# A change to a kernel

A Trainium2 kernel in raw Bass. Each change is traced through the code before it is run; then its result is given, and at the end why.

## The inputs

From the reference program:

~~~python
kernel_name = 'mk_gnn_resnorm_d2_gnn_r8_7d9b43'
_drawn_inputs = setup_inputs
def setup_inputs(seed: int=0):
    np.random.seed(seed)
    _w = jnp.asarray
    def _rec_inputs():
        import jax
        import jax.numpy as jnp
        _gk = jax.random.key(seed)
        x = 0.0001712 + 1 * jax.random.normal(jax.random.fold_in(_gk, 1), (12500, 16), jnp.float32)
        src = jax.random.randint(jax.random.fold_in(_gk, 2), (400000,), 0, 12500, jnp.int32)
        dst = jax.random.randint(jax.random.fold_in(_gk, 3), (400000,), 0, 12500, jnp.int32)
        _o = jnp.argsort(dst, stable=True)
        src = src[_o]
        dst = dst[_o]
        return (x, src, dst)
    x, src, dst = _rec_inputs()
    def _L0_gnn_setup():
        import jax, jax.numpy as jnp
        import numpy as np
        STALK_DIM = 16
        N_NODES = 6250
        N_EDGES = 50000
        HIDDEN = 64
        key = jax.random.key(seed)
        k1, k2, k3, k4 = jax.random.split(key, 4)
        d = STALK_DIM
        x = jax.random.normal(k1, (N_NODES, d), dtype=jnp.float32)
        edge_index = jax.random.randint(k2, (2, N_EDGES), 0, N_NODES, dtype=jnp.int64)
        W1 = jax.random.normal(k3, (HIDDEN, 2 * d), dtype=jnp.float32) * (1.0 / np.sqrt(2 * d))
        b1 = jnp.zeros((HIDDEN,), dtype=jnp.float32)
        W2 = jax.random.normal(k4, (d, HIDDEN), dtype=jnp.float32) * (1.0 / np.sqrt(HIDDEN))
        b2 = jnp.zeros((d,), dtype=jnp.float32)
        return {'x': x, 'edge_index': edge_index, 'W1': W1, 'b1': b1, 'W2': W2, 'b2': b2}
    _L0_gnn_all = _L0_gnn_setup()
    _L0_gnn_in = {k: v for k, v in _L0_gnn_all.items() if k in ('W1', 'b1', 'W2', 'b2')}
    del _L0_gnn_all
    def _L1_gnn_setup():
        import jax, jax.numpy as jnp
        import numpy as np
        key = jax.random.key(seed)
        k1, k2, k3, k4 = jax.random.split(key, 4)
        N, E, D = (12500, 400000, 16)
        x = jax.random.normal(k1, (N, D), dtype=jnp.float32)
        edge_index = jax.random.randint(k2, (2, E), 0, N, dtype=jnp.int64)
        s = 1.0 / np.sqrt(D)
        W1 = jax.random.normal(k3, (D, 16), dtype=jnp.float32) * s
        b1 = jnp.zeros((16,), dtype=jnp.float32)
        W2 = jax.random.normal(k4, (16, 16), dtype=jnp.float32) * s
        b2 = jnp.zeros((16,), dtype=jnp.float32)
        return {'x': x, 'edge_index': edge_index, 'W1': W1, 'b1': b1, 'W2': W2, 'b2': b2}
    _L1_gnn_all = _L1_gnn_setup()
    _L1_gnn_in = {k: v for k, v in _L1_gnn_all.items() if k in ('W1', 'b1', 'W2', 'b2')}
    del _L1_gnn_all
    return {'x': x, 'src': src, 'dst': dst, 'L0_gnn_W1': _L0_gnn_in['W1'], 'L0_gnn_b1': _L0_gnn_in['b1'], 'L0_gnn_W2': _L0_gnn_in['W2'], 'L0_gnn_b2': _L0_gnn_in['b2'], 'L1_gnn_W1': _L1_gnn_in['W1'], 'L1_gnn_b1': _L1_gnn_in['b1'], 'L1_gnn_W2': _L1_gnn_in['W2'], 'L1_gnn_b2': _L1_gnn_in['b2']}
def setup_inputs(seed=0):
    import zlib
    import numpy as np
    out = dict(_drawn_inputs(seed))
    spreads = {'L0_gnn_b1': (0.0, 0.8),
     'L0_gnn_b2': (0.0, 0.53),
     'L1_gnn_b1': (0.0, 0.1),
     'L1_gnn_b2': (0.0, 0.1)}
    factors = {}
    for name, (base, spread) in spreads.items():
        noise = np.random.default_rng([zlib.crc32(name.encode()), seed]).standard_normal(out[name].shape)
        drawn = base * np.exp(spread * noise) if base else spread * noise
        out[name] = jnp.asarray(drawn.astype(out[name].dtype))
    for name, factor in factors.items():
        out[name] = (out[name] * factor).astype(out[name].dtype)
    return out
~~~

## The kernel

This version passes the check below. Parts that the changes do not touch are left out, as marked.

~~~python
import numpy as np
import concourse.bass as bass
import concourse.mybir as mybir
from contextlib import ExitStack
def ceil_div(a, b):
    return -(-a // b)
def gnn_kernel(nc, x, src, dst, mlp_w1, mlp_b1, mlp_w2, mlp_b2, gcn_w1, gcn_b1, gcn_w2, gcn_b2, out):
    F32, I32, BF16, F16 = mybir.dt.float32, mybir.dt.int32, mybir.dt.bfloat16, mybir.dt.float16
    ALU, ACT, AX = mybir.AluOpType, mybir.ActivationFunctionType, mybir.AxisListType
    P = 128
    N, D = x.shape
    E = src.shape[0]
    HID = mlp_w1.shape[0]
    EP = E // P
    T = 25
    GROUPS = EP // T
    SLOTS = 4
    STEP = T * SLOTS
    ITERS = GROUPS // SLOTS
    TP = 8
    TD = T - TP
    QUAD, QUADS, PAIRS = 4, TP // 4, TP // 2
    CHUNK = EP // 25
    assert EP * P == E and GROUPS * T == EP and ITERS * SLOTS + 1 == GROUPS
    assert 2 * HID == P and 2 * D == 32 and EP % 25 == 0
    BANKS = 2
    BATCH = 5
    BATCHES = T // BATCH
    BANK = 512
    SUBS = ceil_div(T, BANK // P)
    PARTS = [range(j * T // SUBS, (j + 1) * T // SUBS) for j in range(SUBS)]
    assert all(len(c) * P <= BANK for c in PARTS)
    NB = ceil_div(N, P)
    PER = P // D
    NG = ceil_div(NB, PER)
    NBP = NG * PER
    NPAD = NB * P
    TAIL = N - (NB - 1) * P
    KT = PER
    NQ = NBP // KT
    R = D + 1
    COPIES = BATCH
    SKIP = 1 << 14
    FAR = 1 << 20
    assert SKIP >= NPAD and FAR >= E
    LN_EPS, DEG_MIN, NORM_MIN = 1e-5, 1e-5, 1e-24
    ctx = ExitStack()
    with ctx:
        ctx.enter_context(nc.allow_non_contiguous_dma(reason="small transposed weights"))
        def sb(name, shape, dt=F32):
            return ctx.enter_context(nc.sbuf_tensor(name, shape, dt))
        def sem(name):
            return ctx.enter_context(nc.semaphore(name))
        def sems(name):
            return [sem(f"{name}{k}") for k in range(SLOTS)]
        def dram(name, shape):
            return nc.dram_tensor(name, shape, F32, kind="Internal").ap()
# ... lines 58 to 61 left out
        src_sums = [dram(f"src_sum{c}", [NPAD, D]) for c in range(COPIES)]
# ... lines 63 to 72 left out
        HOT_WORDS = QUADS * KT * QUAD * P // 2
        early = sb("early", [P, HOT_WORDS])
        hot = early[:, :].bitcast(BF16).rearrange("p (q c e) -> p q c e", q=QUADS, c=KT)
        zeros = early[:, 0:CHUNK * R]
        iota_lo = early[:, CHUNK * R + 1:CHUNK * R + 1 + P * T // 2].bitcast(BF16).rearrange("p (j t) -> p j t", t=T)
        assert CHUNK * R + 1 + P * T // 2 <= HOT_WORDS
        low_row = sb("low_row", [P, QUAD * P], F16)
        parts = sb("parts", [P, KT, 3, NQ * R], BF16)
        picked_sb = sb("picked_sb", [P, 2 * NQ * R])
        ident_h = sb("ident_h", [P, P], F16)
        slot_id = sb("slot_id", [P, KT])
        high_id = sb("high_id", [P, NQ], F16)
        iota_f = sb("iota_f", [P, P])
        ident = sb("ident", [P, P])
        before = sb("before", [P, P])
# ... lines 88 to 97 left out
        gcn_b = [sb(f"gcn_b{l}", [P, D]) for l in (1, 2)]
        WORDS = 2 * EP + T * P + T * NB + 64
        shared = sb("shared", [P, WORDS])
        half = shared[:, :].bitcast(BF16)
        lohi = [[half[:, (2 * e + h) * EP:(2 * e + h + 1) * EP] for h in range(2)] for e in range(2)]
        hot_at = 4 * EP
        hot_lo = [half[:, hot_at + e * P * T:hot_at + (e + 1) * P * T].rearrange("p (j t) -> p j t", t=T)
                  for e in range(2)]
        hot_at += 2 * P * T
        hot_hi = [half[:, hot_at + e * NB * T:hot_at + (e + 1) * NB * T].rearrange("p (j t) -> p j t", t=T)
                  for e in range(2)]
        split_i = shared[:, 2 * EP:3 * EP].bitcast(I32)
        same = shared[:, 0:T * P].bitcast(BF16).rearrange("p (b t e) -> p b t e", b=2, e=P)
        at = T * P
        pairs = []
# ... lines 113 to 120 left out
        PW = (0, R, R + D, R + 2 * D)
# ... lines 122 to 138 left out
        xsd = sb("xsd", [P, SLOTS, T, 2 * R])
        first_tab = sb("first_tab", [P, R])
        xd_in = sb("xd_in", [P, SLOTS, T, R])
        rows = xd_in[:, :, :, :].rearrange("p k t c -> p (k t c)")[:, 0:SLOTS * T * D].rearrange(
            "p (k t c) -> p k t c", k=SLOTS, t=T)
        xt = sb("xt", [2 * D, BANK])
        hid = sb("hid", [P, BANK])
        node_x = sb("node_x", [P, NBP, D])
        node_tab = sb("node_tab", [P, NBP, R + 1])
        node_t = node_tab[:, :, :].rearrange("p h c -> p (h c)")[:, 0:NBP * D].rearrange("p (h c) -> p h c", c=D)
        agg = sb("agg", [P, NB, D])
        wide_tmp = sb("wide_tmp", [P, NBP * R])
        tmp = wide_tmp[:, 0:NB * D].rearrange("p (h c) -> p h c", c=D)
        node_h = sb("node_h", [P, NBP, D])
        cnt = sb("cnt", [P, 2, NB])
        start = sb("start", [P, NB])
        total = sb("total", [P, NB])
        start_i = sb("start_i", [P, NB], I32)
        end_i = sb("end_i", [P, NB], I32)
        has_in = sb("has_in", [P, NB])
# ... lines 159 to 164 left out
        ps = ctx.enter_context(nc.psum_tensor("ps", [P, 8 * BANK], F32))
        ps_xt = ps[0:2 * D, 0:BANK]
        ps_eq = ps[:, BANK:2 * BANK].rearrange("p (t e) -> p t e", e=P)
        ps_h = ps[:, 2 * BANK:3 * BANK]
        ps_mg = ps[:, 3 * BANK:3 * BANK + T * R].rearrange("p (t c) -> p t c", c=R)
        ps_v = ps[:, 4 * BANK:4 * BANK + T * 2 * D].rearrange("p (t c) -> p t c", c=2 * D)
        ps_low = ps[:, 3 * BANK:4 * BANK]
        ps_pair = [ps[:, (6 + b) * BANK:(7 + b) * BANK] for b in range(BANKS)]
        assert T * R <= BANK and T * 2 * D <= 2 * BANK and 2 * NQ * R <= BANK and QUAD * P == BANK
        ps_cnt = [ps[:, e * BANK:e * BANK + NB] for e in range(2)]
        ps_pre, ps_tot = ps[:, 2 * BANK:2 * BANK + NB], ps[:, 3 * BANK:3 * BANK + NB]
        ps_span = ps[:, 0:NB * D]
        ps_nt = ps[:, 0:NG * P]
        ps_nh = ps[:, 4 * BANK:4 * BANK + NG * P]
        edges_cleared, edges_loaded = sem("edges_cleared"), sem("edges_loaded")
        weights_cleared, weights_loaded = sem("weights_cleared"), sem("weights_loaded")
        node_cleared, node_loaded = sem("node_cleared"), sem("node_loaded")
        zeros_ready, dram_cleared = sem("zeros_ready"), sem("dram_cleared")
        consts_ready, pool_made = sem("consts_ready"), sem("pool_made")
        hot_ready, hot_free, counted = sem("hot_ready"), sem("hot_free"), sem("counted")
        prefix_in, prefix_out = sem("prefix_in"), sem("prefix_out")
        sqrt_in, sqrt_out = sem("sqrt_in"), sem("sqrt_out")
        table_ready = [sem(f"table_ready{l}") for l in range(3)]
        table_stored = [sem(f"table_stored{l}") for l in range(3)]
        starts_put, first_row = sem("starts_put"), sem("first_row")
        xd_loaded, xd_spread = sems("xd_loaded"), sem("xd_spread")
        idx_ready = [sem(f"idx_ready{l}") for l in range(3)]
# ... lines 192 to 218 left out
        xd_v = xd_rows.rearrange("(p t) c -> p t c", p=P)
# ... lines 220 to 222 left out
        def _(sp):
            sp.wait_ge(edges_cleared, 1)
            sp.dma_start(src_i[:, 0:EP], src_v).then_inc(edges_loaded, 16)
            sp.dma_start(dst_i, dst_v).then_inc(edges_loaded, 16)
            sp.dma_start(prev_last[1:P, :], dst_v[0:P - 1, EP - 1:EP]).then_inc(edges_loaded, 16)
            sp.dma_start(next_first[0:P - 1, :], dst_v[1:P, 0:1]).then_inc(edges_loaded, 16)
            sp.wait_ge(node_cleared, 1)
            sp.dma_start(node_x[:, 0:NB - 1, :], x[0:(NB - 1) * P, :].rearrange(by_lo, l=P)).then_inc(node_loaded, 16)
            sp.dma_start(node_x[0:TAIL, NB - 1, :], x[(NB - 1) * P:N, :]).then_inc(node_loaded, 16)
            sp.wait_ge(table_ready[0], 1)
            sp.dma_start(table0.rearrange(by_lo, l=P), node_tab[:, 0:NB, 0:R]).then_inc(table_stored[0], 16)
            sp.wait_ge(starts_put, 16 * NB)
            for k in range(SLOTS):
                sp.dma_start(xd_in[:, k], xd_v[:, k * T:(k + 1) * T, :]).then_inc(xd_loaded[k], 16)
                sp.sem_inc(sums_stored[0][k], 16)
            def load_rows(i, k):
                sp.wait_ge(xd_spread, i * SLOTS + (k + 1))
                sp.dma_start(xd_in[:, k], xd_v[:, bass.ds(i * STEP + (STEP + k * T), T), :]).then_inc(xd_loaded[k], 16)
            def store_sums(l, i, k):
                sp.wait_ge(sums_ready[l], i * SLOTS + (k + 1))
                sp.dma_start(runsum_v[l][:, bass.ds(i * STEP + k * T, T), :], sums[:, k]).then_inc(sums_stored[l][k], 16)
            with sp.Fori(0, ITERS - 1) as i:
                for k in range(SLOTS):
                    load_rows(i, k)
                    store_sums(0, i, k)
            load_rows(ITERS - 1, 0)
            for k in range(SLOTS):
                store_sums(0, ITERS - 1, k)
            store_sums(0, ITERS, 0)
            sp.wait_ge(merged_ready, GROUPS + 1)
            for b in range(SLOTS):
                sp.wait_ge(scattered[b], 16 * T * (ITERS + (b == 0)))
            for c in range(COPIES):
                sp.dma_start(acc_in[c], src_sums[c].rearrange(by_lo, l=P)).then_inc(acc_loaded, 16)
            for l in (1, 2):
                sp.wait_ge(table_ready[l], 1)
                sp.dma_start(tables[l - 1].rearrange(by_lo, l=P), node_t[:, 0:NB, :]).then_inc(table_stored[l], 16)
                for k in range(SLOTS):
                    sp.sem_inc(sums_stored[l][k], 16)
                with sp.Fori(0, ITERS) as i:
                    for k in range(SLOTS):
                        store_sums(l, i, k)
                store_sums(l, ITERS, 0)
            sp.wait_ge(out_ready, 1)
            sp.dma_start(out[0:(NB - 1) * P, :].rearrange(by_lo, l=P), agg[:, 0:NB - 1, :]).then_inc(out_stored, 16)
            sp.dma_start(out[(NB - 1) * P:N, :], agg[0:TAIL, NB - 1, :]).then_inc(out_stored, 16)
            sp.wait_ge(out_stored, 32)
        @block.gpsimd
        def _(pool):
            pool.memset(ident[:, :], 0.0).then_inc(pool_made, 1)
            pool.memset(before[:, :], 1.0).then_inc(pool_made, 1)
            pool.iota(iota_lo[:, :, :], pattern=[[1, P], [0, T]], base=0, channel_multiplier=0,
                      allow_small_or_imprecise_dtypes=True)
            pool.iota(iota_f[:, :], pattern=[[1, P]], base=0, channel_multiplier=0,
                      allow_small_or_imprecise_dtypes=True)
            pool.iota(slot_id[:, :], pattern=[[P, KT]], base=0, channel_multiplier=1,
                      allow_small_or_imprecise_dtypes=True)
            pool.iota(high_id[:, :], pattern=[[KT * P, NQ]], base=0, channel_multiplier=0,
                      allow_small_or_imprecise_dtypes=True)
            pool.iota(pow_i[:, :], pattern=[[0, 1]], base=127 + 63, channel_multiplier=-1)
            pool.wait_ge(pool_made, 2)
            pool.affine_select(out=ident[:, :], in_=ident[:, :], compare_op=ALU.not_equal, fill=1.0,
                               base=0, pattern=[[-1, P]], channel_multiplier=1)
            pool.affine_select(out=before[:, :], in_=before[:, :], compare_op=ALU.is_gt, fill=0.0,
                               base=0, pattern=[[1, P]], channel_multiplier=-1).then_inc(consts_ready, 1)
            def hold(semaphore, value):
                pool.wait_ge(semaphore, value)
                pool.sem_inc(pool_turn, 1)
            def gather(into, table, index):
                return pool.indirect_dma_start(out=into, out_offset=None, in_=table,
                                               in_offset=bass.IndirectOffsetOnAxis(index, 0))
            pool.wait_ge(table_stored[0], 16)
            pool.wait_ge(dram_cleared, 16 * (EP // CHUNK + COPIES))
            for h in range(NB):
                pool.indirect_dma_start(
                    out=xd_rows, out_offset=bass.IndirectOffsetOnAxis(start_i[:, h:h + 1], 0),
                    in_=node_tab[:, h, 1:R + 1], in_offset=None, bounds_check=E - 1, oob_is_err=False,
                ).then_inc(starts_put, 16)
            gather(first_tab[:, :], table0, first_i[:, :]).then_inc(first_row, 16)
            def gather_sources(k, j):
                for t in range(j * TD // BATCHES, (j + 1) * TD // BATCHES):
                    gather(xsd[:, k, t, 0:R], table0, idx[:, k, t:t + 1]).then_inc(gathered[0][k], 16)
            def scatter_messages(k, j):
                for t in range(j * BATCH, (j + 1) * BATCH):
                    pool.indirect_dma_start(
                        out=src_sums[t % COPIES], out_offset=bass.IndirectOffsetOnAxis(put_i[:, k, t:t + 1], 0),
                        in_=merged[:, k, t, :], in_offset=None, bounds_check=NPAD - 1, oob_is_err=False,
                        compute_op=ALU.add).then_inc(scattered[k], 16)
            LAG = SLOTS - 1
            def scatter_batch(i, b, j):
                if j == 0:
                    hold(merged_ready, i * SLOTS + (b + 2))
                    if b > 0:
                        hold(scattered[b - 1], i * (16 * T) + 16 * T)
                    elif not isinstance(i, int) or i > 0:
                        hold(scattered[SLOTS - 1], i * (16 * T))
                else:
                    hold(scattered[b], i * (16 * T) + 16 * BATCH * j)
                scatter_messages(b, j)
            for k in range(LAG):
                pool.wait_ge(idx_ready[0], k + 1)
                for j in range(BATCHES):
                    gather_sources(k, j)
            def gather_and_scatter(i, k, b_i, b):
                hold(idx_ready[0], i * SLOTS + (k + 1))
                for j in range(BATCHES):
                    gather_sources(k, j)
                    scatter_batch(b_i, b, j)
# ... lines 331 to 339 left out
            def gather_ends(l):
                for k in range(SLOTS):
                    pool.wait_ge(sums_stored[l][k], 16 * (ITERS + 1 + (k == 0)))
                for h in range(NB):
                    gather(agg[:, h, :], runsums[l], end_i[:, h:h + 1]).then_inc(ends_got[l], 16)
            gather_ends(0)
            for l in (1, 2):
                pool.wait_ge(table_stored[l], 16)
                def gather_rows(i, k):
                    hold(idx_ready[l], i * SLOTS + (k + 1))
                    for t in range(TD):
                        gather(rows[:, k, t, :], tables[l - 1], idx[:, k, t:t + 1]).then_inc(gathered[l][k], 16)
# ... lines 352 to 357 left out
        def _(act):
            act.wait_ge(weights_cleared, 1)
            w1_t = mlp_w1.rearrange("o f -> f o")
            w2_t = mlp_w2.rearrange("o f -> f o")
            n = 0
            for to, of in (
# ... lines 364 to 369 left out
                *((gcn_w[l][b * D:(b + 1) * D, b * D:(b + 1) * D], w)
                  for l, w in enumerate((gcn_w1, gcn_w2)) for b in range(PER)),
            ):
                act.dma_start(to, of).then_inc(weights_loaded, 16)
                n += 1
            assert n == 11 + 2 * PER
            act.wait_ge(zeros_ready, 1)
            for c in range(0, EP, CHUNK):
                act.dma_start(xd_v[:, c:c + CHUNK, :], zeros.rearrange("p (t c) -> p t c", c=R)).then_inc(dram_cleared, 16)
            for c in range(COPIES):
                act.dma_start(src_sums[c].rearrange("(p h) c -> p (h c)", p=P), zeros[:, 0:NB * D]).then_inc(dram_cleared, 16)
            def root(n):
                act.wait_ge(sqrt_in, n)
                act.activation(st[1][:, :], st[0][:, :], ACT.Sqrt).then_inc(sqrt_out, 1)
            root(1)
            root(2)
            act.wait_ge(weights_loaded, 16 * (11 + 2 * PER))
            def copy_low(l, n):
                act.wait_ge(low_ready[l], n)
                act.activation(low_row[:, :], ps_low, ACT.Copy).then_inc(low_copied[l], 1)
            def turn(g, second, first):
                for j, cols in enumerate(PARTS):
                    w = len(cols) * P
                    act.wait_ge(xt_ready, g * SUBS + (j + 1))
                    act.activation(xt[:, 0:w], ps_xt[:, 0:w], ACT.Copy).then_inc(xt_copied, 1)
                    if j == 1 and second:
                        copy_low(0, g * QUADS + 2 * QUADS)
                    if j == SUBS - 1 and first:
                        copy_low(0, g * QUADS + (2 * QUADS + 1))
                    act.wait_ge(h_ready, g * SUBS + (j + 1))
                    act.activation(hid[:, 0:w], ps_h[:, 0:w], ACT.Relu, bias=b1c[:, :]).then_inc(h_done, 1)
            for n in range(QUADS + 1):
                copy_low(0, n + 1)
# ... lines 403 to 407 left out
            for l in (1, 2):
                act.wait_ge(nt_ready, l)
                for c in range(0, NG * P, BANK):
                    e = min(c + BANK, NG * P)
                    last = act.activation(node_xt[:, c:e], ps_nt[:, c:e], ACT.Copy)
                last.then_inc(nt_copied, 1)
                with act.Fori(0, GROUPS * QUADS + 1) as n:
                    copy_low(l, n + 1)
                act.wait_ge(tanh_in, l)
                act.activation(node_h[:, 0:NB, :], agg[:, :, :], ACT.Tanh).then_inc(tanh_out, 1)
            root(4)
        @block.tensor
        def _(pe):
            pe.wait_ge(zeros_ready, 1)
            for e in range(2):
                nc.tensor.matmul(ps_cnt[e], zeros[:, 0:P], zeros[:, 0:NB], start=True, stop=False)
            with pe.Fori(0, GROUPS) as i:
                for e in range(2):
                    pe.wait_ge(hot_ready, i * 2 + (e + 1))
                    for t in range(T):
                        last = nc.tensor.matmul(ps_cnt[e], hot_lo[e][:, :, t], hot_hi[e][:, :, t], start=False, stop=False)
                    last.then_inc(hot_free, 1)
            for e in range(2):
                last = nc.tensor.matmul(ps_cnt[e], zeros[:, 0:P], zeros[:, 0:NB], start=False, stop=True)
            last.then_inc(counted, 1)
            pe.wait_ge(consts_ready, 1)
            pe.wait_ge(prefix_in, 1)
            nc.tensor.matmul(ps_pre, before[:, :], cnt[:, 1, :], start=True, stop=True)
            nc.tensor.matmul(ps_tot, ones[:, :], cnt[:, 1, :], start=True, stop=True).then_inc(prefix_out, 1)
            pe.wait_ge(weights_loaded, 16 * (11 + 2 * PER))
            def spread_low(l, k, q):
                for u in range(QUAD):
                    t = TD + q * QUAD + u
                    last = nc.tensor.matmul(ps_low[:, u * P:(u + 1) * P], low_s[:, k, t:t + 1].to_broadcast([P, P]),
                                            ident_h[:, :], start=True, stop=True)
                last.then_inc(low_ready[l], 1)
            def gather_column(l, w, u, bank):
                q, c0, at = u // QUAD, u % QUAD * P, u % 2 * NQ * w
                for c in range(KT):
                    for part in range(3):
                        last = nc.tensor.matmul(ps_pair[bank][:, at:at + NQ * w], hot[:, q, c, c0:c0 + P],
                                                parts[:, c, part, 0:NQ * w],
                                                start=c == part == 0, stop=c == KT - 1 and part == 2)
                if u % 2:
                    last.then_inc(pair_ready[l], 1)
            def count(i, k, per, more):
                return i * (SLOTS * per) + (k * per + more)
            def merge(i, k):
                pe.wait_ge(msgs_ready, count(i, k, 1, 1))
                for t in range(T):
                    for part in range(3):
                        w = R if part == 0 else D
                        last = nc.tensor.matmul(ps_mg[:, t, 0:w], same[:, k % 2, t, :], msg_parts[:, t, PW[part]:PW[part] + w],
                                                start=part == 0, stop=part == 2)
                last.then_inc(merge_ready, 1)
            def turn(i, k, merges=True, nexts=2):
                s = k % SLOTS
                columns = {0: (0,), 1: (1,), 2: (2,), 3: (3,), 4: (4, 5), 5: (6,), 6: (7,)}
# ... lines 466 to 468 left out
                def reflections(j):
                    pe.wait_ge(h_done, count(i, k, SUBS, j + 1))
                    if j == 0:
                        pe.wait_ge(v_free, count(i, k, 1, 1))
                    for u, t in enumerate(PARTS[j]):
                        last = nc.tensor.matmul(ps_v[:, t, :], hid[:, u * P:(u + 1) * P], w2c[:, :], start=True, stop=True)
                    if j == SUBS - 1:
                        last.then_inc(v_ready, 1)
                for j, cols in enumerate(PARTS):
# ... lines 478 to 503 left out
                    w = len(cols) * P
                    nc.tensor.matmul(ps_h[:, 0:w], w1c[:, :], xt[:, 0:w], start=True, stop=True).then_inc(h_ready, 1)
                reflections(SUBS - 1)
                pe.wait_ge(same_ready, count(i, k, SUBS, SUBS))
                if merges:
                    if nexts > 1:
                        pe.wait_ge(low_copied[0], count(i, k, QUADS, 2 * QUADS + 1))
                    else:
                        pe.wait_ge(low_copied[0], GROUPS * QUADS)
                    merge(i, k - 1)
            pe.wait_ge(parts_ready[0], 1)
# ... lines 515 to 533 left out
            def spans(l):
                pe.wait_ge(span_in[l], 1)
                flat = tmp[:, :, :].rearrange("p h c -> p (h c)")
                for c in range(0, NB * D, BANK):
                    e = min(c + BANK, NB * D)
                    last = nc.tensor.matmul(ps_span[:, c:e], last_lo[:, :], flat[:, c:e], start=True, stop=True)
                last.then_inc(span_out[l], 1)
            spans(0)
            for l in (1, 2):
# ... lines 543 to 552 left out
                def gather_group(i, k):
                    for q in range(QUADS):
                        pe.wait_ge(slot_hot[l], count(i, k, QUADS, q + 1))
                        if q == QUADS - 1:
                            pe.wait_ge(idx_ready[l], count(i, k, 1, 2))
                            spread_low(l, (k + 1) % SLOTS, 0)
                        else:
                            spread_low(l, k, q + 1)
                        for u in range(q * QUAD, (q + 1) * QUAD):
                            if u % 2 == 0:
                                pe.wait_ge(pair_free[l], count(i, k, PAIRS, u // 2 + 1))
                            gather_column(l, D, u, u // 2 % BANKS)
# ... lines 565 to 570 left out
                gather_group(ITERS, 0)
                pe.wait_ge(low_copied[l], GROUPS * QUADS + 1)
                spans(l)
        @block.vector
        def _(dve):
# ... lines 576 to 578 left out
            def step(ins):
                done[0] += 1
                ins.then_inc(dve_done, 1)
                dve.wait_ge(dve_done, base[0] + done[0])
            v.memset(prev_last[:, :], -1)
            v.memset(src_i[:, EP:], 0)
# ... lines 585 to 591 left out
            v.memset(node_x[:, :, :], 0.0).then_inc(node_cleared, 1)
            v.memset(zeros, 0.0).then_inc(zeros_ready, 1)
            v.memset(ones[:, :], 1.0)
            v.memset(node_tab[:, :, :], 0.0)
            step(v.memset(node_h[:, :, :], 0.0))
            dve.wait_ge(consts_ready, 1)
            v.tensor_copy(ident_h[:, :], ident[:, :])
            step(v.tensor_scalar(pow2_i[:, :], pow_i[:, :], 23, None, ALU.logical_shift_left))
# ... lines 600 to 606 left out
            v.tensor_tensor(keep[:, 1:EP], dst_i[:, 1:EP], dst_i[:, 0:EP - 1], ALU.is_equal)
            v.tensor_tensor(keep[:, 0:1], dst_i[:, 0:1], prev_last[:, :], ALU.is_equal)
            v.tensor_tensor(runs_on[:, :], dst_i[:, EP - 1:EP], next_first[:, :], ALU.is_equal)
            v.tensor_copy(first_i[:, :], dst_i[:, 0:1])
            v.tensor_scalar(last_lohi_i[:, 0:1], dst_i[:, EP - 1:EP], P - 1, None, ALU.bitwise_and)
            step(v.tensor_scalar(last_lohi_i[:, 1:2], dst_i[:, EP - 1:EP], P.bit_length() - 1, None, ALU.arith_shift_right))
            step(v.tensor_copy(last_lohi[:, :], last_lohi_i[:, :]))
            v.tensor_scalar(last_lo[:, :], iota_f[:, :], last_lohi[:, 0:1], None, ALU.is_equal)
            step(v.tensor_scalar(last_hi[:, :], iota_f[:, 0:NB], last_lohi[:, 1:2], None, ALU.is_equal))
            def one_hots(e, col):
                lo = lohi[e][0][:, bass.ds(col, T)].unsqueeze(1)
                hi = lohi[e][1][:, bass.ds(col, T)].unsqueeze(1)
                v.tensor_tensor(hot_lo[e], lo.to_broadcast([P, P, T]), iota_lo, ALU.is_equal)
                v.tensor_tensor(hot_hi[e], hi.to_broadcast([P, NB, T]), iota_lo[:, 0:NB, :], ALU.is_equal).then_inc(hot_ready, 1)
            for e in range(2):
                one_hots(e, 0)
            with dve.Fori(1, GROUPS) as i:
                for e in range(2):
                    dve.wait_ge(hot_free, i * 2 + (e - 1))
                    one_hots(e, i * T)
            dve.wait_ge(counted, 1)
            for e in range(2):
                last = v.tensor_copy(cnt[:, e, :], ps_cnt[e])
            step(last)
            def rsqrt(n, to, arg):
                dve.wait_ge(sqrt_out, n)
                step(v.reciprocal(st[2][:, :], st[1][:, :]))
                step(v.tensor_tensor(st[3][:, :], st[2][:, :], st[2][:, :], ALU.mult))
                step(v.tensor_tensor(st[3][:, :], st[3][:, :], arg, ALU.mult))
                step(v.tensor_scalar(st[3][:, :], st[3][:, :], -0.5, 1.5, ALU.mult, ALU.add))
                step(v.tensor_tensor(to, st[2][:, :], st[3][:, :], ALU.mult))
            step(v.tensor_tensor(st[0][:, :], cnt[:, 0, :], cnt[:, 1, :], ALU.add))
            v.tensor_scalar(st[0][:, :], st[0][:, :], DEG_MIN, None, ALU.max).then_inc(sqrt_in, 1)
            dve.wait_ge(sqrt_in, 1)
            rsqrt(1, dis[:, :], st[0][:, :])
            v.tensor_scalar(st[0][:, :], cnt[:, 1, :], 1.0, None, ALU.add).then_inc(sqrt_in, 1)
            dve.wait_ge(sqrt_in, 2)
            rsqrt(2, dinv[:, :], st[0][:, :])
            v.tensor_scalar(has_in[:, :], cnt[:, 1, :], 0.0, None, ALU.is_gt).then_inc(prefix_in, 1)
            dve.wait_ge(prefix_out, 1)
            step(v.tensor_copy(st[0][:, :], ps_tot))
# ... lines 648 to 657 left out
            v.tensor_copy(node_tab[:, 0:NB, R:R + 1], dis[:, :].unsqueeze(2))
            v.tensor_copy(node_tab[:, 0:NB, 0:1], dis[:, :].unsqueeze(2)).then_inc(table_ready[0], 1)
            step(v.tensor_scalar(split_i, src_i[:, 0:EP], KT * P - 1, None, ALU.bitwise_and))
            step(v.tensor_copy(low_h[:, 0:EP], split_i))
            step(v.tensor_tensor(high_h[:, 0:EP], src_i[:, 0:EP], split_i, ALU.subtract))
            def split_table(l, table, w):
# ... lines 664 to 674 left out
                dve.wait_ge(parts_ready[l], 1)
            def stage(l, k, col):
                if l == 0:
                    v.tensor_copy(src_f[:, k, :], src_i[:, bass.ds(col, T)])
                v.tensor_copy(keep_s[:, k, :], keep[:, bass.ds(col, T)])
                v.tensor_copy(low_s[:, k, :], low_h[:, bass.ds(col, T)])
                step(v.tensor_copy(high_s[:, k, :], high_h[:, bass.ds(col, T)]))
                v.tensor_tensor(high_hot[:, k, :, :], high_s[:, k, TD:].unsqueeze(2).to_broadcast([P, TP, NQ]),
                                high_id[:, :].unsqueeze(1).to_broadcast([P, TP, NQ]), ALU.is_equal)
                v.tensor_copy(idx[:, k, :], src_i[:, bass.ds(col, T)]).then_inc(idx_ready[l], 1)
            def count(i, k, per, more):
                return i * (SLOTS * per) + (k * per + more)
            def hot_rows(l, i, k, q):
                dve.wait_ge(low_copied[l], count(i, k, QUADS, q + 1))
                for c in range(KT):
                    last = v.tensor_scalar(hot[:, q, c, :], low_row[:, :], slot_id[:, c:c + 1], None, ALU.is_equal)
                last.then_inc(slot_hot[l], 1)
            def pick(l, w, i, k, pair, bank, to):
                s = k % SLOTS
                prods = picked_sb[:, 0:2 * NQ * w].rearrange("p (t b c) -> p t b c", t=2, c=w)
                dve.wait_ge(pair_ready[l], count(i, k, PAIRS, pair + 1))
                v.tensor_tensor(prods, ps_pair[bank][:, 0:2 * NQ * w].rearrange("p (t b c) -> p t b c", t=2, c=w),
                                high_hot[:, s, 2 * pair:2 * pair + 2, :].unsqueeze(3).to_broadcast([P, 2, NQ, w]),
                                ALU.mult).then_inc(pair_free[l], 1)
                dve.wait_ge(pair_free[l], count(i, k, PAIRS, pair + 1 + BANKS))
                v.tensor_reduce(to, prods.rearrange("p t b c -> p t c b"), AX.X, ALU.add).then_inc(picked[l], 1)
                dve.wait_ge(picked[l], count(i, k, PAIRS, pair + 1))
            def running_sums(l, i, k, values):
                s = k % SLOTS
                dve.wait_ge(sums_stored[l][s], (i + k // SLOTS) * 16 + 16)
                for c in range(D):
                    last = v.tensor_tensor_scan(sums[:, s, :, c], keep_s[:, s, :], values(c),
                                                sums[:, (s - 1) % SLOTS, T - 1, c:c + 1], ALU.mult, ALU.add)
                last.then_inc(sums_ready[l], 1)
                dve.wait_ge(sums_ready[l], count(i, k, 1, 1))
            def start_pass(l):
                step(v.memset(sums[:, SLOTS - 1, T - 1, :], 0.0))
                for k in range(SLOTS):
                    stage(l, k, k * T)
                dve.wait_ge(idx_ready[l], SLOTS)
                dve.sem_inc(pair_free[l], BANKS)
            split_table(0, node_tab[:, :, 0:R], R)
            step(v.tensor_copy(msg_parts[:, :, D], pow2.to_broadcast([P, T])))
            dve.sem_inc(v_free, 1)
            dve.sem_inc(merged_ready, 1)
            start_pass(0)
            dve.wait_ge(weights_loaded, 16 * (11 + 2 * PER))
            dve.wait_ge(first_row, 16)
            v.tensor_copy(xsd[:, SLOTS - 1, T - 1, R:R + D], first_tab[:, 1:R])
            step(v.tensor_copy(xsd[:, SLOTS - 1, T - 1, R + D:2 * R], first_tab[:, 0:1]))
            def spread_rows(i, k):
                s = k % SLOTS
                dve.wait_ge(xd_loaded[s], (i + k // SLOTS) * 16 + 16)
                for c in range(R):
                    last = v.tensor_tensor_scan(xsd[:, s, :, R + c], keep_s[:, s, :], xd_in[:, s, :, c],
                                                xsd[:, (s - 1) % SLOTS, T - 1, R + c:R + c + 1], ALU.mult, ALU.add)
                last.then_inc(xd_spread, 1)
                dve.wait_ge(xd_spread, count(i, k, 1, 1))
            def equal_sources(i, k, j):
                s, part = k % SLOTS, PARTS[j]
                cols, w = slice(part.start, part.stop), len(part)
                dve.wait_ge(row_ready, count(i, k, SUBS, j + 1))
                v.tensor_tensor(same[:, k % 2, cols, :], ps_eq[:, 0:w, :],
                                src_f[:, s, cols].unsqueeze(2).to_broadcast([P, w, P]), ALU.is_equal).then_inc(same_ready, 1)
            def pick_rows(i, k, pair):
                t = TD + 2 * pair
                pick(0, R, i, k, pair, pair % BANKS, xsd[:, k % SLOTS, t:t + 2, 0:R])
            def turn(i, k, nexts=3):
                g1 = count(i, k, 1, 1)
                wide = [P, T, 2, D]
                def equal(j):
                    if nexts > 0:
                        equal_sources(i, k + 1, j)
                def hot(q):
                    if nexts > 1:
                        hot_rows(0, i, k + 2, q)
                def pick(pair):
                    if nexts > 1:
                        pick_rows(i, k + 2, pair)
                dve.wait_ge(v_ready, g1)
                v.tensor_tensor(refl.rearrange("p t s c -> p t (s c)"), ps_v,
                                b2c[:, :].unsqueeze(1).to_broadcast([P, T, 2 * D]), ALU.add).then_inc(v_free, 1)
                dve.wait_ge(v_free, count(i, k, 1, 2))
                step(v.tensor_tensor(prod, refl, refl, ALU.mult))
# ... lines 759 to 802 left out
                    hot_rows(0, i, k + 3, 0)
                dve.wait_ge(merge_ready, g1)
                step(v.tensor_scalar(late, ps_mg[:, :, D], lead_max[:, :], float(SKIP), ALU.is_gt, ALU.mult))
                step(v.tensor_tensor(put_i[:, k % SLOTS, :], late, src_f[:, k % SLOTS, :], ALU.add))
                v.tensor_copy(merged[:, k % SLOTS, :, :], ps_mg[:, :, 0:D]).then_inc(merged_ready, 1)
                stage(0, k % SLOTS, i * STEP + (STEP + k * T))
            spread_rows(0, 0)
            spread_rows(0, 1)
            for q in range(QUADS):
                hot_rows(0, 0, 0, q)
                pick_rows(0, 0, 2 * q)
                pick_rows(0, 0, 2 * q + 1)
            hot_rows(0, 0, 1, 0)
            for j in range(SUBS):
                equal_sources(0, 0, j)
                if j in (1, 3, 4, 6):
                    pick_rows(0, 1, (1, 3, 4, 6).index(j))
                if j == 2:
                    hot_rows(0, 0, 1, 1)
            hot_rows(0, 0, 2, 0)
            LINKS = 22
            before_loop = done[0]
            with dve.Fori(0, ITERS - 1) as i:
                done[0], base[0] = 0, i * (LINKS * SLOTS) + before_loop
                for k in range(SLOTS):
# ... lines 828 to 832 left out
            def node_sums(l):
                step(v.tensor_scalar(last_row[:, :], sums[:, (GROUPS - 1) % SLOTS, T - 1, :], runs_on[:, :], None, ALU.mult))
                v.tensor_tensor(tmp[:, :, :], last_hi[:, :].unsqueeze(2).to_broadcast([P, NB, D]),
                                last_row[:, :].unsqueeze(1).to_broadcast([P, NB, D]), ALU.mult).then_inc(span_in[l], 1)
                dve.wait_ge(ends_got[l], 16 * NB)
                step(v.tensor_tensor(agg[:, :, :], agg[:, :, :], has_in[:, :].unsqueeze(2).to_broadcast([P, NB, D]), ALU.mult))
                dve.wait_ge(span_out[l], 1)
                step(v.tensor_tensor(agg[:, :, :], agg[:, :, :], ps_span.rearrange("p (h c) -> p h c", c=D), ALU.add))
            def per_node(a):
                return a[:, :].unsqueeze(2).to_broadcast([P, NB, D])
            def layernorm(n, to, a):
                step(v.tensor_reduce(st[0][:, :], a, AX.X, ALU.add))
                step(v.tensor_scalar(st[0][:, :], st[0][:, :], 1.0 / D, None, ALU.mult))
                step(v.tensor_tensor(a, a, per_node(st[0]), ALU.subtract))
                step(v.tensor_tensor(tmp[:, :, :], a, a, ALU.mult))
                step(v.tensor_reduce(st[0][:, :], tmp[:, :, :], AX.X, ALU.add))
                v.tensor_scalar(st[0][:, :], st[0][:, :], 1.0 / D, LN_EPS, ALU.mult, ALU.add).then_inc(sqrt_in, 1)
                dve.wait_ge(sqrt_in, n)
                rsqrt(n, st[3][:, :], st[0][:, :])
                return v.tensor_tensor(to, a, per_node(st[3]), ALU.mult)
            node_sums(0)
            dve.wait_ge(acc_loaded, 16 * COPIES)
            for c in range(COPIES):
                step(v.tensor_tensor(agg[:, :, :], agg[:, :, :], acc_in[c], ALU.add))
# ... lines 857 to 862 left out
            for l in (1, 2):
# ... lines 864 to 872 left out
                def turn(i, k):
                    to = rows[:, k, TD:, :]
                    pick(l, D, i, k, 0, 0, to[:, 0:2, :])
                    hot_rows(l, i, k, 1)
                    pick(l, D, i, k, 1, 1, to[:, 2:4, :])
                    pick(l, D, i, k, 2, 0, to[:, 4:6, :])
                    hot_rows(l, i, k + 1, 0)
                    pick(l, D, i, k, 3, 1, to[:, 6:8, :])
                    dve.wait_ge(gathered[l][k], i * (16 * TD) + 16 * TD)
                    running_sums(l, i, k, lambda c: rows[:, k, :, c])
                    stage(l, k, i * STEP + (STEP + k * T))
# ... lines 884 to 895 left out
                v.tensor_tensor(agg[:, :, :], agg[:, :, :], gcn_b[l - 1][:, :].unsqueeze(1).to_broadcast([P, NB, D]),
                                ALU.add).then_inc(tanh_in, 1)
                dve.wait_ge(tanh_out, l)
                if l == 1:
# ... lines 900 to 902 left out
_INS = ['x', 'src', 'dst', 'L0_gnn_W1', 'L0_gnn_b1', 'L0_gnn_W2', 'L0_gnn_b2',
        'L1_gnn_W1', 'L1_gnn_b1', 'L1_gnn_W2', 'L1_gnn_b2']
def kernel(**inputs):
# ... lines 906 to 911 left out
    for name in _INS:
        a = _np.ascontiguousarray(inputs[name])
        arrays[f"in_{name}_dram"] = a
        args.append(nc.dram_tensor(f"in_{name}_dram", a.shape, _mybir.dt.from_np(a.dtype), kind="ExternalInput").ap())
    args.append(nc.dram_tensor("out_0_dram", inputs["x"].shape, _mybir.dt.float32, kind="ExternalOutput").ap())
# ... lines 917 to 920 left out
~~~

## The check

Each version is built for the chip and then run in the instruction-level simulator with its race detector on. The run must end, and the outputs must be finite and agree with the reference within bounds. A version can fail by a data race, a semaphore race, a deadlock, NaN or inf, wrong values, a read of memory that it has not written, or a refusal by the build. The simulator fills memory that was never written with NaN and refuses most reads of bytes that still belong to an earlier tile.

## Change 1, to the kernel above

~~~diff
--- before.py
+++ after.py
@@ -19,6 +19,8 @@
     ITERS = GROUPS // SLOTS
     TP = 8
     TD = T - TP
+    TS = 11
+    TH = T - TS
     QUAD, QUADS, PAIRS = 4, TP // 4, TP // 2
     CHUNK = EP // 25
     assert EP * P == E and GROUPS * T == EP and ITERS * SLOTS + 1 == GROUPS
@@ -76,6 +78,8 @@
         zeros = early[:, 0:CHUNK * R]
         iota_lo = early[:, CHUNK * R + 1:CHUNK * R + 1 + P * T // 2].bitcast(BF16).rearrange("p (j t) -> p j t", t=T)
         assert CHUNK * R + 1 + P * T // 2 <= HOT_WORDS
+        step_at = [sb(f"step_at{e}", [P, TS]) for e in range(2)]
+        differ = sb("differ", [P, P])
         low_row = sb("low_row", [P, QUAD * P], F16)
         parts = sb("parts", [P, KT, 3, NQ * R], BF16)
         picked_sb = sb("picked_sb", [P, 2 * NQ * R])
@@ -101,8 +105,10 @@
         half = shared[:, :].bitcast(BF16)
         lohi = [[half[:, (2 * e + h) * EP:(2 * e + h + 1) * EP] for h in range(2)] for e in range(2)]
         hot_at = 4 * EP
-        hot_lo = [half[:, hot_at + e * P * T:hot_at + (e + 1) * P * T].rearrange("p (j t) -> p j t", t=T)
+        hot_lo = [half[:, hot_at + e * P * T:hot_at + e * P * T + P * TH].rearrange("p (j t) -> p j t", t=TH)
                   for e in range(2)]
+        step_lo = [half[:, hot_at + e * P * T + P * TH:hot_at + (e + 1) * P * T].rearrange("p (t j) -> p t j", j=P)
+                   for e in range(2)]
         hot_at += 2 * P * T
         hot_hi = [half[:, hot_at + e * NB * T:hot_at + (e + 1) * NB * T].rearrange("p (j t) -> p j t", t=T)
                   for e in range(2)]
@@ -149,6 +155,7 @@
         agg = sb("agg", [P, NB, D])
         wide_tmp = sb("wide_tmp", [P, NBP * R])
         tmp = wide_tmp[:, 0:NB * D].rearrange("p (h c) -> p h c", c=D)
+        cum = wide_tmp[:, 0:2 * NB]
         node_h = sb("node_h", [P, NBP, D])
         cnt = sb("cnt", [P, 2, NB])
         start = sb("start", [P, NB])
@@ -171,7 +178,8 @@
         ps_low = ps[:, 3 * BANK:4 * BANK]
         ps_pair = [ps[:, (6 + b) * BANK:(7 + b) * BANK] for b in range(BANKS)]
         assert T * R <= BANK and T * 2 * D <= 2 * BANK and 2 * NQ * R <= BANK and QUAD * P == BANK
-        ps_cnt = [ps[:, e * BANK:e * BANK + NB] for e in range(2)]
+        ps_cnt = [ps[:, e * BANK:e * BANK + 2 * NB] for e in range(2)]
+        ps_dif = ps[:, 2 * BANK:2 * BANK + 2 * NB]
         ps_pre, ps_tot = ps[:, 2 * BANK:2 * BANK + NB], ps[:, 3 * BANK:3 * BANK + NB]
         ps_span = ps[:, 0:NB * D]
         ps_nt = ps[:, 0:NG * P]
@@ -182,6 +190,8 @@
         zeros_ready, dram_cleared = sem("zeros_ready"), sem("dram_cleared")
         consts_ready, pool_made = sem("consts_ready"), sem("pool_made")
         hot_ready, hot_free, counted = sem("hot_ready"), sem("hot_free"), sem("counted")
+        step_at_ready, steps_ready = sem("step_at_ready"), sem("steps_ready")
+        cum_ready, differed = sem("cum_ready"), sem("differed")
         prefix_in, prefix_out = sem("prefix_in"), sem("prefix_out")
         sqrt_in, sqrt_out = sem("sqrt_in"), sem("sqrt_out")
         table_ready = [sem(f"table_ready{l}") for l in range(3)]
@@ -229,6 +239,11 @@
             sp.wait_ge(node_cleared, 1)
             sp.dma_start(node_x[:, 0:NB - 1, :], x[0:(NB - 1) * P, :].rearrange(by_lo, l=P)).then_inc(node_loaded, 16)
             sp.dma_start(node_x[0:TAIL, NB - 1, :], x[(NB - 1) * P:N, :]).then_inc(node_loaded, 16)
+            sp.wait_ge(zeros_ready, 1)
+            for c in range(0, EP, CHUNK):
+                sp.dma_start(xd_v[:, c:c + CHUNK, :], zeros.rearrange("p (t c) -> p t c", c=R)).then_inc(dram_cleared, 16)
+            for c in range(COPIES):
+                sp.dma_start(src_sums[c].rearrange("(p h) c -> p (h c)", p=P), zeros[:, 0:NB * D]).then_inc(dram_cleared, 16)
             sp.wait_ge(table_ready[0], 1)
             sp.dma_start(table0.rearrange(by_lo, l=P), node_tab[:, 0:NB, 0:R]).then_inc(table_stored[0], 16)
             sp.wait_ge(starts_put, 16 * NB)
@@ -271,6 +286,7 @@
         def _(pool):
             pool.memset(ident[:, :], 0.0).then_inc(pool_made, 1)
             pool.memset(before[:, :], 1.0).then_inc(pool_made, 1)
+            pool.memset(differ[:, :], 0.0).then_inc(pool_made, 1)
             pool.iota(iota_lo[:, :, :], pattern=[[1, P], [0, T]], base=0, channel_multiplier=0,
                       allow_small_or_imprecise_dtypes=True)
             pool.iota(iota_f[:, :], pattern=[[1, P]], base=0, channel_multiplier=0,
@@ -280,11 +296,16 @@
             pool.iota(high_id[:, :], pattern=[[KT * P, NQ]], base=0, channel_multiplier=0,
                       allow_small_or_imprecise_dtypes=True)
             pool.iota(pow_i[:, :], pattern=[[0, 1]], base=127 + 63, channel_multiplier=-1)
-            pool.wait_ge(pool_made, 2)
+            pool.wait_ge(pool_made, 3)
             pool.affine_select(out=ident[:, :], in_=ident[:, :], compare_op=ALU.not_equal, fill=1.0,
                                base=0, pattern=[[-1, P]], channel_multiplier=1)
             pool.affine_select(out=before[:, :], in_=before[:, :], compare_op=ALU.is_gt, fill=0.0,
-                               base=0, pattern=[[1, P]], channel_multiplier=-1).then_inc(consts_ready, 1)
+                               base=0, pattern=[[1, P]], channel_multiplier=-1)
+            for n, (base, fill) in enumerate(((0, 1.0), (1, -1.0), (1 - P, 1.0))):
+                pool.affine_select(out=differ[:, :], in_=differ[:, :], compare_op=ALU.not_equal, fill=fill,
+                                   base=base, pattern=[[-1, P]], channel_multiplier=1).then_inc(pool_made, 1)
+                pool.wait_ge(pool_made, 4 + n)
+            pool.sem_inc(consts_ready, 1)
             def hold(semaphore, value):
                 pool.wait_ge(semaphore, value)
                 pool.sem_inc(pool_turn, 1)
@@ -373,11 +394,13 @@
                 act.dma_start(to, of).then_inc(weights_loaded, 16)
                 n += 1
             assert n == 11 + 2 * PER
-            act.wait_ge(zeros_ready, 1)
-            for c in range(0, EP, CHUNK):
-                act.dma_start(xd_v[:, c:c + CHUNK, :], zeros.rearrange("p (t c) -> p t c", c=R)).then_inc(dram_cleared, 16)
-            for c in range(COPIES):
-                act.dma_start(src_sums[c].rearrange("(p h) c -> p (h c)", p=P), zeros[:, 0:NB * D]).then_inc(dram_cleared, 16)
+            act.wait_ge(consts_ready, 1)
+            with act.Fori(0, GROUPS) as i:
+                for e in range(2):
+                    act.wait_ge(step_at_ready, i * 2 + (e + 1))
+                    for t in range(TS):
+                        last = act.activation(step_lo[e][:, t, :], iota_f[:, :], ACT.Sign, bias=step_at[e][:, t:t + 1])
+                    last.then_inc(steps_ready, 1)
             def root(n):
                 act.wait_ge(sqrt_in, n)
                 act.activation(st[1][:, :], st[0][:, :], ACT.Sqrt).then_inc(sqrt_out, 1)
@@ -420,17 +443,23 @@
         def _(pe):
             pe.wait_ge(zeros_ready, 1)
             for e in range(2):
-                nc.tensor.matmul(ps_cnt[e], zeros[:, 0:P], zeros[:, 0:NB], start=True, stop=False)
+                nc.tensor.matmul(ps_cnt[e], zeros[:, 0:P], zeros[:, 0:2 * NB], start=True, stop=False)
             with pe.Fori(0, GROUPS) as i:
                 for e in range(2):
                     pe.wait_ge(hot_ready, i * 2 + (e + 1))
-                    for t in range(T):
-                        last = nc.tensor.matmul(ps_cnt[e], hot_lo[e][:, :, t], hot_hi[e][:, :, t], start=False, stop=False)
+                    for t in range(TH):
+                        nc.tensor.matmul(ps_cnt[e][:, 0:NB], hot_lo[e][:, :, t], hot_hi[e][:, :, t], start=False, stop=False)
+                    pe.wait_ge(steps_ready, i * 2 + (e + 1))
+                    for t in range(TS):
+                        last = nc.tensor.matmul(ps_cnt[e][:, NB:2 * NB], step_lo[e][:, t, :], hot_hi[e][:, :, TH + t],
+                                                start=False, stop=False)
                     last.then_inc(hot_free, 1)
             for e in range(2):
-                last = nc.tensor.matmul(ps_cnt[e], zeros[:, 0:P], zeros[:, 0:NB], start=False, stop=True)
+                last = nc.tensor.matmul(ps_cnt[e], zeros[:, 0:P], zeros[:, 0:2 * NB], start=False, stop=True)
             last.then_inc(counted, 1)
             pe.wait_ge(consts_ready, 1)
+            pe.wait_ge(cum_ready, 1)
+            nc.tensor.matmul(ps_dif, differ[:, :], cum, start=True, stop=True).then_inc(differed, 1)
             pe.wait_ge(prefix_in, 1)
             nc.tensor.matmul(ps_pre, before[:, :], cnt[:, 1, :], start=True, stop=True)
             nc.tensor.matmul(ps_tot, ones[:, :], cnt[:, 1, :], start=True, stop=True).then_inc(prefix_out, 1)
@@ -614,9 +643,11 @@
             v.tensor_scalar(last_lo[:, :], iota_f[:, :], last_lohi[:, 0:1], None, ALU.is_equal)
             step(v.tensor_scalar(last_hi[:, :], iota_f[:, 0:NB], last_lohi[:, 1:2], None, ALU.is_equal))
             def one_hots(e, col):
-                lo = lohi[e][0][:, bass.ds(col, T)].unsqueeze(1)
+                v.tensor_scalar(step_at[e][:, :], lohi[e][0][:, bass.ds(col + TH, TS)], -1.0, 0.5, ALU.mult,
+                                ALU.add).then_inc(step_at_ready, 1)
+                lo = lohi[e][0][:, bass.ds(col, TH)].unsqueeze(1)
                 hi = lohi[e][1][:, bass.ds(col, T)].unsqueeze(1)
-                v.tensor_tensor(hot_lo[e], lo.to_broadcast([P, P, T]), iota_lo, ALU.is_equal)
+                v.tensor_tensor(hot_lo[e], lo.to_broadcast([P, P, TH]), iota_lo[:, :, 0:TH], ALU.is_equal)
                 v.tensor_tensor(hot_hi[e], hi.to_broadcast([P, NB, T]), iota_lo[:, 0:NB, :], ALU.is_equal).then_inc(hot_ready, 1)
             for e in range(2):
                 one_hots(e, 0)
@@ -626,8 +657,13 @@
                     one_hots(e, i * T)
             dve.wait_ge(counted, 1)
             for e in range(2):
-                last = v.tensor_copy(cnt[:, e, :], ps_cnt[e])
-            step(last)
+                v.tensor_copy(cnt[:, e, :], ps_cnt[e][:, 0:NB])
+                last = v.tensor_copy(cum[:, e * NB:(e + 1) * NB], ps_cnt[e][:, NB:2 * NB])
+            last.then_inc(cum_ready, 1)
+            dve.wait_ge(differed, 1)
+            wide = cum.rearrange("p (e h) -> p e h", e=2)
+            step(v.tensor_scalar(wide, ps_dif.rearrange("p (e h) -> p e h", e=2), 0.5, None, ALU.mult))
+            step(v.tensor_tensor(cnt[:, :, :], cnt[:, :, :], wide, ALU.add))
             def rsqrt(n, to, arg):
                 dve.wait_ge(sqrt_out, n)
                 step(v.reciprocal(st[2][:, :], st[1][:, :]))
@@ -719,9 +755,6 @@
             dve.sem_inc(merged_ready, 1)
             start_pass(0)
             dve.wait_ge(weights_loaded, 16 * (11 + 2 * PER))
-            dve.wait_ge(first_row, 16)
-            v.tensor_copy(xsd[:, SLOTS - 1, T - 1, R:R + D], first_tab[:, 1:R])
-            step(v.tensor_copy(xsd[:, SLOTS - 1, T - 1, R + D:2 * R], first_tab[:, 0:1]))
             def spread_rows(i, k):
                 s = k % SLOTS
                 dve.wait_ge(xd_loaded[s], (i + k // SLOTS) * 16 + 16)
@@ -806,13 +839,16 @@
                 step(v.tensor_tensor(put_i[:, k % SLOTS, :], late, src_f[:, k % SLOTS, :], ALU.add))
                 v.tensor_copy(merged[:, k % SLOTS, :, :], ps_mg[:, :, 0:D]).then_inc(merged_ready, 1)
                 stage(0, k % SLOTS, i * STEP + (STEP + k * T))
-            spread_rows(0, 0)
-            spread_rows(0, 1)
             for q in range(QUADS):
                 hot_rows(0, 0, 0, q)
                 pick_rows(0, 0, 2 * q)
                 pick_rows(0, 0, 2 * q + 1)
             hot_rows(0, 0, 1, 0)
+            dve.wait_ge(first_row, 16)
+            v.tensor_copy(xsd[:, SLOTS - 1, T - 1, R:R + D], first_tab[:, 1:R])
+            step(v.tensor_copy(xsd[:, SLOTS - 1, T - 1, R + D:2 * R], first_tab[:, 0:1]))
+            spread_rows(0, 0)
+            spread_rows(0, 1)
             for j in range(SUBS):
                 equal_sources(0, 0, j)
                 if j in (1, 3, 4, 6):
~~~

### Trace

1. Hunks in order.
- Constants: TS=11, TH=14.
- SBUF: adds `step_at0/1` [128,11] and `differ` [128,128]; cuts each `hot_lo` area into `hot_lo` (t=14) and `step_lo` (11×128); adds `cum` over `wide_tmp`.
- PSUM: `ps_cnt` grows to 196 columns in banks 0 and 1; `ps_dif` lies in bank 2.
- Four new semaphores: `step_at_ready`, `steps_ready`, `cum_ready`, `differed`.
- SP takes over the DRAM clearing DMAs from ACT.
- Pool builds `differ`, and `consts_ready` becomes a `sem_inc`.
- ACT gains a Sign loop.
- PE splits the count matmuls and adds one on `differ`.
- DVE writes `step_at`, then combines the counts.
- DVE's `first_row` wait, the two `first_tab` copies and `spread_rows(0, 0)`, `spread_rows(0, 1)` move after the first `hot_rows`/`pick_rows`.

2. Sizes. EP=3125, GROUPS=125, ITERS=31, NB=98, R=17, CHUNK=125. `hot_lo` uses 128·14=1792 elements and `step_lo` 1408, together 3200=P·T, so e=1 starts where it did. 2·NB=196 columns are 784 bytes, inside a 2 KiB bank. `zeros` is 2125 words wide, enough for `zeros[:, 0:2 * NB]`. New SBUF is 512+88 bytes per partition; the total cannot be formed from the printed lines.

3. Is the arithmetic right? `step_at = 0.5 - lo`, so Sign(j − lo + 0.5) is +1 for j ≥ lo and −1 otherwise, never Sign(0). With S[j] the sum, S[j]−S[j−1]=2·count[j], and S[0]+S[127]=2·count[0]. `differ[k,m]` must hold 1 at k=m, −1 at k=m−1, and 1 at (127,0). The selects test base+p−j: base 0 gives p=j, base 1 gives j=p+1 with −1, base −127 gives p=127, j=0. All three match, and the factor 0.5 follows. The ±1 values are exact in bf16, and the bias is an fp32 [P,1] operand. Sign is among the functions that the Trainium skill's ScalarE page lists at a budget of 1 ULP.

4. Accumulation bits. The opening `start=True` matmul covers all 196 columns and 128 partitions of each count bank. The following matmuls use `start=False` on columns 0:98 and 98:196, with their bits set, so they add. No second start falls into banks 0 or 1 before `counted`.

5. Count loop hand-offs. For i=0, DVE raises `step_at_ready` to 1 and 2. ACT waits i·2+e+1, writes 11 columns and raises `steps_ready`; PE waits the same number before the step matmuls, then raises `hot_free`. For i=1, e=0 DVE waits `hot_free`≥1, so the previous matmuls on both parts of slot 0 are done. For i=60, e=1 it waits 120, the increment of (59,1). For i=124, e=1 it waits 248, that of (123,1). `step_at[e]` is safe too, because PE needed ACT's finish before raising `hot_free`. The last trip asks ACT and PE for 250, which DVE supplies. No cycle: DVE runs behind only by a completed use.

6. Constants. Three memsets make `pool_made` 3; each `differ` select is waited for at 4, 5, 6. `before` lost its increment. Can `consts_ready` come early? Each Q7 core takes instructions in order and an instruction completes only when all eight finish, so the completed later select implies that the `before` select and the iotas are done. ACT waits `consts_ready` before reading `iota_f`.

7. Combining. The copies of `cum` end in `cum_ready`, which PE waits for; DVE waits `differed` before overwriting `cum` and reading `ps_dif`. `ps_pre` reuses bank 2 only after `prefix_in`, which follows those DVE steps. `cnt` was copied before the instruction that raised `cum_ready`, so the later add reads it complete.

8. Clearing DMAs. They read `zeros` = `early[:, 0:2125]` after `zeros_ready`, 25 for `xd_rows` and 5 for `src_sums`, each adding 16 to `dram_cleared`. Pool waits 480 before scattering. SP issues them before waiting for `table_ready[0]`; DVE reaches that without needing SP's later work. Destination contents remain ordered.

9. Who waits for the *reads* of `zeros`? `hot` is a view of the same `early`. `hot[:, 0, c, :]` for c=0..7 covers words 0–2047, and q=1 covers 2048–4095. So `hot_rows(0, 0, 0, 0)` overwrites exactly what the 30 DMAs read. Formerly DVE first executed `dve.wait_ge(first_row, 16)`: that DMA is issued by Pool after `pool.wait_ge(dram_cleared, 16 * (EP // CHUNK + COPIES))`. `spread_rows(0, 0)` gave a second path through `xd_loaded` and `starts_put`. Both now stand after `hot_rows(0, 0, 0, q)` and `hot_rows(0, 0, 1, 0)`.

10. Does another wait close it? Before the first hot write the printed DVE waits are `consts_ready`, `hot_free`, `counted`, `differed`, `sqrt_out`, `prefix_out`, `parts_ready`, `idx_ready`, `weights_loaded` and `low_copied[0]`. `counted` closes only PE's reads of `zeros`. `weights_loaded` belongs to ACT's weight loads, another semaphore. `low_copied[0]` comes from ACT's `copy_low` after PE's `spread_low`; the printed parts of both engines never wait on `dram_cleared`. SP's own order does not help: DVE waits on edge and node loads, issued earlier. The Trainium skill's DMA page gives only the full completion count as proof that a transfer is done. Parts of `kernel`, `split_table` and `turn` are left out; no printed line supplies the wait.

11. Could the long counting loop hide it? 125 groups of work probably outlast the transfers, so the values may be right. Elapsed time is not an ordering, though, and a happens-before detector sees DMA reads and a DVE write of words 0–2047 unordered.

12. The moved `first_tab` copies. They write slot 3, t=24, columns 17–33; the earlier `pick_rows` write slot 0, t from 17, columns 0–16. They are disjoint, and the copies precede `spread_rows(0, 0)`. Whether PE's prologue needs `xd_spread` before the first picks is in left-out lines, so no deadlock is claimed.

13. Weighing: counting, matrix, PSUM and loop semaphores hold. The one fault found is the write-after-read on `early`, between the clearing DMAs' reads of `zeros` and the first `hot_rows` writes. It rests on the removed `first_row` and `xd_loaded` waits and is unordered on every schedule. The forecast is a data race; residual doubt lies in unprinted DVE lines.

Verdict before the run: it fails with a data race (chance of passing: 20 in 100).

### Result

The version failed with a data race.

~~~text
RaceCondition: Single-core race (core 0)
WRITE(early) without proper synchronization with prior op READ(early) that updates dram_cleared to 400, but this WRITE only waited on dram_cleared >= 0. The prior op is SDMA packets on HWDGE queue of SP (qSPDynamicHW) engines 0,1,2,3,4,5,6,7,8,9,10,11,12,13,14,15 (#30 on engine 0).
Prior Instruction I-85 :  SP DMACopy out=[dt.float32@xd_rows_set+51000:[[53125, 128], [1, 2125]]] in=[dt.float32@early_set:[[4096, 128], [1, 2125]]] queue=qSPDynamicHW mode=Copy oob_is_err=True cce_op=AluOpType.bypass single_packet=False ant_dge_precooked=True  update:S[dram_cleared]+=16
Current Instruction I-10151 : DVE TensorScalarPtr wait:S[low_copied0]>=1 out=[dt.bfloat16@early_set:[[8192, 128], [1, 512]]] in=[dt.float16@low_row_set:[[512, 128], [1, 512]], dt.float32@slot_id_set:[[8, 128], [1, 1]]] op0=AluOpType.is_equal reverse0=False op1=AluOpType.bypass reverse1=False apply_transpose=False is_tensor_scalar_addr=False is_scalar_tensor_tensor=False is_tensor_tensor_scan=False negate_second_output=False 
~~~

## Trying a fix

Step 9 found this fault: I-85, at offset 51000 = 24·2125, is SP's 25th clearing read of `zeros`, bringing `dram_cleared` to 400, and I-10151 is the first `hot_rows` write. DVE needs the full 480 there, covering the five `src_sums` reads too.

~~~diff
--- before.py
+++ after.py
@@ -840,4 +840,5 @@
                 v.tensor_copy(merged[:, k % SLOTS, :, :], ps_mg[:, :, 0:D]).then_inc(merged_ready, 1)
                 stage(0, k % SLOTS, i * STEP + (STEP + k * T))
+            dve.wait_ge(dram_cleared, 16 * (EP // CHUNK + COPIES))
             for q in range(QUADS):
                 hot_rows(0, 0, 0, q)
~~~

All 30 increments of 16 are counted before DVE writes `hot`, so every clearing read is finished, and the later `hot_rows` follow on the same engine. SP issues these transfers with waits on only early DVE signals, so no cycle arises. The moved `first_row` and `spread_rows` lines stay put. The remaining risk is a second race or an order in PE's left-out prologue that the first message hid; it looks small. Chance of passing: 88 in 100.

The patched version passed the check.

The run confirms that the 480 wait closes the race and that no second fault was hidden behind it; the patched version was not run on a chip. The patch cures the fault and adds only the order needed, since each of the 30 DMAs reads words that `hot_rows(0, 0, 0, 0)` overwrites. It keeps every hunk of the change.

## Why change 1 failed

The deciding rule is the Trainium skill's DMA page: only the full completion count proves a transfer done. Before the change, `dve.wait_ge(first_row, 16)` carried that count to DVE through Pool's wait on `dram_cleared`. Moving that wait and `spread_rows(0, 0)` behind the first hot writes set off the fault; moving the DMAs to SP did not. On a chip nothing orders the pair either, so a late DMA could store one-hot data instead of zeros.

The trace in hindsight. Steps 9 and 10 decided it: the aliasing of `early`, and the lost `first_row` and `xd_loaded` paths.

Step 9 is false in "overwrites exactly what the 30 DMAs read": q=0 covers words 0–2047, while the `xd_rows` DMAs read 0–2124 (words 2048–2124 fall to q=1) and the five `src_sums` DMAs read 98·16 = 1568 words.

Step 10 is false in "the printed DVE waits are": its list omits `dve.wait_ge(sqrt_in, 1)`, `dve.wait_ge(sqrt_in, 2)` and the `dve_done` waits, none of which concerns the DMAs.

Step 10's "DVE waits on edge and node loads" rested on left-out lines. The message settles that no unseen line supplied a `dram_cleared` wait. The patched version settles step 12's doubt: the moved copies and `spread_rows` cause no deadlock.

To carry over. When a change moves a wait later on an engine, list every buffer that the wait protected, directly or through other engines' waits, including DMA source reads of an aliased view, and check each write that now runs before it.
